# A change to a kernel

A Trainium2 kernel in raw Bass for eight cores. Each change is traced through the code before it is run; then its result is given, and at the end why.

## The inputs

From the reference program:

~~~python
kernel_name = 'mk_seq_preln_d1_jaxref_1024_35d2e1'
def setup_inputs(seed: int = 0):
    np.random.seed(seed)
    _w = jnp.asarray
    def _L0_attn_setup():
        import jax, jax.numpy as jnp
        import numpy as np
        EMBED = 1024
        N_HEAD = 16
        HEAD_DIM = EMBED // N_HEAD
        key = jax.random.key(seed)
        ks = jax.random.split(key, 9)
        def xavier(k, shape, fan_in, fan_out):
            bound = float(np.sqrt(6.0 / (fan_in + fan_out)))
            return jax.random.uniform(k, shape, jnp.float32, -bound, bound)
        x = jax.random.normal(ks[0], (4, 2048, EMBED), jnp.float32)
        wq = xavier(ks[1], (N_HEAD, EMBED, HEAD_DIM), EMBED, HEAD_DIM)
        wk = xavier(ks[2], (N_HEAD, EMBED, HEAD_DIM), EMBED, HEAD_DIM)
        wv = xavier(ks[3], (N_HEAD, EMBED, HEAD_DIM), EMBED, HEAD_DIM)
        bq = jnp.zeros((N_HEAD, 1, HEAD_DIM), jnp.float32)
        bk = jnp.zeros((N_HEAD, 1, HEAD_DIM), jnp.float32)
        bv = jnp.zeros((N_HEAD, 1, HEAD_DIM), jnp.float32)
        bnd = 1.0 / float(np.sqrt(EMBED))
        wo = jax.random.uniform(ks[4], (EMBED, EMBED), jnp.float32, -bnd, bnd)
        bo = jax.random.uniform(ks[5], (EMBED,), jnp.float32, -bnd, bnd)
        return {'x': x, 'wq': wq, 'bq': bq, 'wk': wk, 'bk': bk, 'wv': wv, 'bv': bv, 'wo': wo, 'bo': bo}
    _L0_attn_in = _L0_attn_setup()
    def _L0_ffn_setup():
        import jax, jax.numpy as jnp
        import numpy as np
        D_IN, D_HID = (1024, 4096)
        def _ternary(key, shape):
            return jax.random.randint(key, shape, -1, 2).astype(jnp.float32)
        def _tlin(x, w, s):
            return jnp.einsum('bsi,oi->bso', x, w) * s
        key = jax.random.key(seed)
        ks = jax.random.split(key, 12)
        inv = lambda fan: 1.0 / np.sqrt(fan).astype(np.float32)
        return {'x': jax.random.normal(ks[0], (4, 2048, D_IN), dtype=jnp.float32), 'w1_w': _ternary(ks[1], (D_HID, D_IN)), 'w1_s': jax.random.uniform(ks[2], (D_HID,), dtype=jnp.float32) * inv(D_IN), 'w2_w': _ternary(ks[3], (D_HID, D_IN)), 'w2_s': jax.random.uniform(ks[4], (D_HID,), dtype=jnp.float32) * inv(D_IN), 'h1_w': _ternary(ks[5], (D_HID, D_HID)), 'h1_s': jax.random.uniform(ks[6], (D_HID,), dtype=jnp.float32) * inv(D_HID), 'h2_w': _ternary(ks[7], (D_HID, D_HID)), 'h2_s': jax.random.uniform(ks[8], (D_HID,), dtype=jnp.float32) * inv(D_HID), 'w3_w': _ternary(ks[9], (D_IN, D_HID)), 'w3_s': jax.random.uniform(ks[10], (D_IN,), dtype=jnp.float32) * inv(D_HID)}
    _L0_ffn_in = _L0_ffn_setup()
    _d = {
        "L0_attn_x": _L0_attn_in["x"],
        "L0_attn_wq": _L0_attn_in["wq"],
        "L0_attn_bq": _L0_attn_in["bq"],
        "L0_attn_wk": _L0_attn_in["wk"],
        "L0_attn_bk": _L0_attn_in["bk"],
        "L0_attn_wv": _L0_attn_in["wv"],
        "L0_attn_bv": _L0_attn_in["bv"],
        "L0_attn_wo": _L0_attn_in["wo"],
        "L0_attn_bo": _L0_attn_in["bo"],
        "L0_ffn_w1_w": _L0_ffn_in["w1_w"],
        "L0_ffn_w1_s": _L0_ffn_in["w1_s"],
        "L0_ffn_w2_w": _L0_ffn_in["w2_w"],
        "L0_ffn_w2_s": _L0_ffn_in["w2_s"],
        "L0_ffn_h1_w": _L0_ffn_in["h1_w"],
        "L0_ffn_h1_s": _L0_ffn_in["h1_s"],
        "L0_ffn_h2_w": _L0_ffn_in["h2_w"],
        "L0_ffn_h2_s": _L0_ffn_in["h2_s"],
        "L0_ffn_w3_w": _L0_ffn_in["w3_w"],
        "L0_ffn_w3_s": _L0_ffn_in["w3_s"],
    }
    _x0 = _d["L0_attn_x"]
    _d["L0_attn_x"] = jax.random.normal(jax.random.fold_in(jax.random.key(seed), 1), (8, 2048, 1024), dtype=_x0.dtype)
    del _x0
    return _d
~~~

## The kernel

This version passes the check below. Parts that the changes do not touch are left out, as marked.

~~~python
import numpy as np
from contextlib import ExitStack
import concourse.bass as bass
import concourse.mybir as mybir
from concourse.bass_utils import run_bass_kernel_spmd
F32 = mybir.dt.float32
BF16 = mybir.dt.bfloat16
AF = mybir.ActivationFunctionType
ALU = mybir.AluOpType
AX = mybir.AxisListType
B, S, D, H, E, HID = 8, 2048, 1024, 16, 64, 4096
KD = D // 128
KH = HID // 128
NPAIR = H // 2
# ... lines 15 to 18 left out
AR = {
# ... lines 20 to 47 left out
    "ones2":   (177568, 4),
    "bqs":     (177600, 32),
    "bks":     (177632, 32),
    "cneg":    (177664, 32),
    "mats_lo": (0,      114688),
    "raw":     (114688, 32768),
# ... lines 54 to 62 stand in the diff
def build_nc():
    nc = bass.Bass("TRN2", target_bir_lowering=False)
    xst = nc.dram_tensor("xst", [128, KD * S], F32, kind="ExternalInput").ap()
    wq_d = nc.dram_tensor("wq", [128, 8192], F32, kind="ExternalInput").ap()
    wk_d = nc.dram_tensor("wk", [128, 8192], F32, kind="ExternalInput").ap()
    wv_d = nc.dram_tensor("wv", [128, 8192], F32, kind="ExternalInput").ap()
    wo_d = nc.dram_tensor("wo", [128, 8192], F32, kind="ExternalInput").ap()
    bq_d = nc.dram_tensor("bq", [128, 8], F32, kind="ExternalInput").ap()
    bk_d = nc.dram_tensor("bk", [128, 8], F32, kind="ExternalInput").ap()
    bv_d = nc.dram_tensor("bvr", [1, 1024], F32, kind="ExternalInput").ap()
    bo_d = nc.dram_tensor("bo", [128, 8], F32, kind="ExternalInput").ap()
    w1_d = nc.dram_tensor("w1", [KH, 128, KD * 128], F32, kind="ExternalInput").ap()
    w2_d = nc.dram_tensor("w2", [KH, 128, KD * 128], F32, kind="ExternalInput").ap()
    h1_d = nc.dram_tensor("h1", [KH, 128, KH * 128], F32, kind="ExternalInput").ap()
    h2_d = nc.dram_tensor("h2", [KH, 128, KH * 128], F32, kind="ExternalInput").ap()
    w3_d = nc.dram_tensor("w3", [KD, 128, KH * 128], F32, kind="ExternalInput").ap()
    s1_d = nc.dram_tensor("s1", [128, KH], F32, kind="ExternalInput").ap()
    s2_d = nc.dram_tensor("s2", [128, KH], F32, kind="ExternalInput").ap()
    sh1_d = nc.dram_tensor("sh1", [128, KH], F32, kind="ExternalInput").ap()
    sh2_d = nc.dram_tensor("sh2", [128, KH], F32, kind="ExternalInput").ap()
    s3_d = nc.dram_tensor("s3", [128, KD], F32, kind="ExternalInput").ap()
# ... lines 84 to 90 stand in the diff
    sp = np.zeros((16, NPAIR * 128), np.float32)
    for j in range(NPAIR):
        sp[2 * j, j * 128: j * 128 + 64] = 1.0
        sp[2 * j + 1, j * 128 + 64: j * 128 + 128] = 1.0
    selpair_c = nc.inline_tensor(sp, "selpair_c").ap()
    bo_sb = nc.alloc_sbuf_tensor("bo_sb", [128, 8], F32)[:]
# ... lines 97 to 104 left out
    def arena(name, shape, dtype, as_name=None):
        off, sz = AR[name]
        esz = 2 if dtype == BF16 else 4
        nbytes = int(np.prod(shape[1:])) * esz
        assert nbytes <= sz, (name, nbytes, sz)
        return nc.alloc_sbuf_tensor_at(as_name or name, shape, dtype,
                                       offset=arena_base + off)[:]
# ... lines 112 to 142 left out
    sqbf2 = arena("sqbf2", [128, 2 * S], BF16)
    rowbuf2 = arena("rowbuf2", [1, 2 * S], F32)
    raw = arena("raw", [128, 2 * 8192], BF16)
    wsum = arena("wsum", [128, 5 * 2048], BF16)
    c1buf = arena("c1buf", [128, 512], F32)
# ... lines 148 to 156 stand in the diff
    x2r = [nc.alloc_sbuf_tensor_at("x2r%d" % s, [128, 2048], F32,
                                   offset=arena_base + MOFF[s])[:] for s in range(9)]
    ostg = [nc.alloc_sbuf_tensor_at("ostg%d" % s, [128, 2048], F32,
                                    offset=arena_base + MOFF[s] + 8192)[:] for s in range(9)]
    n = {"v": 0, "sc": 0, "pe": 0, "exp": 0, "att": 0, "scx": 0, "dcp": 0}
    es = ExitStack()
    with es:
# ... lines 164 to 279 left out
        with nc.Block() as blk:
# ... lines 281 to 297 left out
            def _(sy):
                sy.dma_start(xbuf, xst).then_inc(s_x, 16)
                sy.dma_start(ones_sb, ones_c).then_inc(s_const, 16)
                sy.dma_start(onescol_sb, onescol_c).then_inc(s_const, 16)
# ... lines 302 to 346 left out
        ):
# ... lines 348 to 408 left out
            def emit_att(t, I, c, exp_wait=False):
# ... lines 410 to 416 left out
                elif I == 1 and c == 0:
# ... lines 418 to 431 left out
            with nc.Block() as blk:
                def emit_evac_one(v, j, w, hh):
                    v.wait_ge(s_pe, proj_pe[(j, w, hh)])
                    dst = q_sb if w == "q" else k_sb
                    bias = bqs if w == "q" else bks
                    v.wait_ge(s_v, n["v"])
                    v.tensor_scalar(
                        dst[:, j * S + hh * 1024: j * S + (hh + 1) * 1024],
# ... lines 440 to 466 left out
                def v_reduce(v, pe_val, col):
# ... lines 468 to 470 left out
                    v.reduce_max(crow[0:1, col:col + 1], ps_x[0:1, 0:1024],
                                 axis=AX.X).then_inc(s_xe, 1)
# ... lines 473 to 549 left out
                for j in range(NPAIR):
# ... lines 551 to 558 left out
                    for qq in range(4):
                        I = I0 + qq
                        @blk.tensor
                        def _(t, j=j, qq=qq, I=I, jn=jn, have_next=have_next):
# ... lines 563 to 572 left out
                            elif qq == 1 and have_next:
                                side[1] = [("qn", jn, 0)]
                                side[3] = [("qn", jn, 1)]
                            elif qq == 2 and have_next:
                                side[1] = [("kn", jn, 0)]
                                side[3] = [("kn", jn, 1)]
                            elif qq == 3 and have_next:
                                side[1] = [("cr", jn)]
                            for c in range(TC):
# ... lines 582 to 586 left out
                                for item in side.get(c, ()):
                                    kind = item[0]
                                    if kind == "v":
                                        emit_vchunk(t, item[1])
                                    elif kind == "proj":
                                        emit_proj(t, item[1], item[2], item[3])
                                    elif kind == "qn":
                                        qn_pe[(item[1], item[2])] = emit_norm(
                                            t, item[1], item[2], s2q_val[item[1]])
                                    elif kind == "kn":
# ... lines 597 to 606 left out
                        def _(v, j=j, qq=qq, I=I, jn=jn, have_next=have_next):
                            if qq == 0:
# ... lines 609 to 631 left out
                                elif have_next:
# ... lines 633 to 637 left out
                            elif qq == 1 and have_next:
                                c_qn_V(v, jn)
                            elif qq == 2 and have_next:
                                c_kn_V(v, jn)
                            elif qq == 3 and have_next:
# ... lines 643 to 677 left out
                    def _(sy, j=j, I0=I0):
                        if j == 0:
                            sy.wait_ge(s_vt, TC)
                            sy.dma_start(selpair_sb, selpair_c).then_inc(s_const, 16)
                        for qq in range(4):
                            I = I0 + qq
                            jj, qqq = ILIST[I]
                            for kk, row in ((2 * I, 2 * jj), (2 * I + 1, 2 * jj + 1)):
                                sy.wait_ge(s_v, dtmp_vals[kk])
                                if kk >= 2:
                                    sy.wait_ge(sdd[kk % 2], 16 * (kk // 2))
                                sy.dma_start(
# ... lines 690 to 724 left out
        with nc.psum_tensor("ps_sxb", [1, S], F32) as ps_sxb:
            with nc.psum_tensor("ps_wo", [128, 2 * 1024], F32) as ps_wo:
                with nc.Block() as blk:
# ... lines 728 to 731 left out
                    def _(sy):
                        for m in range(KD):
                            if m >= 2:
                                sy.wait_ge(s_v, v0 + 2 * (m - 1))
                            sy.dma_start(xrb[:, (m % 2) * S:(m % 2) * S + S],
# ... lines 737 to 787 left out
                    def _(sy):
                        for m in range(KD):
                            sy.wait_ge(s_v, v0 + 2 * m + 2)
                            sy.dma_start(x2hbm[:, m * S:(m + 1) * S],
# ... lines 792 to 843 left out
        NP = 16
        NP3 = KD // 2
        worder = [m for i in range(NP) for m in (i, i + NP)]
        stages = []
        free = [7, 8]
        cur = dict(zip(("B11", "B22", "T1", "T3", "T4", "T6", "T7"), range(7)))
        g0 = 0
# ... lines 851 to 858 stand in the diff
                g0 += NP
            stages.append(("w3", hf, dict(cur), list(free), None, g0))
            g0 += NP3
        GH = 2 * NP + NP3
        xn = [mats[7], mats[stages[3][3][0]]]
        xr_o = [stages[3][3][1], stages[7][3][1]]
        lsrc = {"h1": h1_d, "h2": h2_d, "w3": w3_d}
        lsc = {"h1": sh1_sb, "h2": sh2_sb}
        psrc = []
        for lay, hf, ins_, fr, nxt, gb in stages:
            if lay in ("h1", "h2"):
# ... lines 870 to 877 stand in the diff
        def ablk(g, name):
            o = (g % 2) * 8192 + {"A11": 0, "A12": 1, "A21": 2, "A22": 3}[name] * 2048
            return raw[:, o:o + 2048]
# ... lines 881 to 896 stand in the diff
                o = (g % 2) * 2048 + {"Y": 0, "Z": 1, "X": 2, "W": 3}[name] * 512
                return ps_f[:, o:o + 512]
            def half(c, which):
                o = (c % 2) * 2048 + which * 1024
                return ps_f[:, o:o + 1024]
            with nc.Block() as blk:
# ... lines 903 to 907 left out
                def _(g):
                    def top(p):
                        lay, r0, r1 = psrc[p]
                        if p >= 2:
                            g.wait_ge(sem["m3"], p - 1)
                            g.wait_ge(sem["S5"], p - 1)
                            g.wait_ge(sem["S1"], p - 1)
# ... lines 915 to 918 left out
                    def bot(p, after_w12=None):
                        lay, r0, r1 = psrc[p]
                        if p >= 2:
                            g.wait_ge(sem["m4"], p - 1)
                            g.wait_ge(sem["S2"], p - 1)
                            g.wait_ge(sem["S1"], p - 1)
                            g.wait_ge(sem["S6"], p - 1)
                            g.wait_ge(sem["S7"], p - 1)
                        if after_w12 is not None:
# ... lines 928 to 940 left out
                    for hf in range(2):
                        pg = hf * GH
                        if hf == 1:
                            top(pg)
                            bot(pg)
                            g.wait_ge(sem["m4"], pg)
                            g.wait_ge(sem["S2"], pg)
                            g.wait_ge(sem["S1"], pg)
# ... lines 949 to 958 left out
                        bot(pg + 1, (hf + 1) * 2 * NP)
                        for p in range(pg + 2, pg + GH):
                            top(p)
                            bot(p)
                @blk.sync
# ... lines 964 to 1019 stand in the diff
                def _(t):
                    t.wait_ge(s_v, vrows)
                    for hf in range(2):
                        ins = None
                        for nn in range(2):
# ... lines 1025 to 1032 left out
                    def product(dst, wt, mat, start, done, kwait=None):
                        ins = None
                        for k in range(NP):
                            if k == NP - 1 and kwait is not None:
                                t.wait_ge(*kwait)
                            ins = t.matmul(dst, wt[:, k * 128:(k + 1) * 128],
                                           mat[:, k * 512:(k + 1) * 512],
# ... lines 1040 to 1046 stand in the diff
                                c = hf * 2 * NP + q
                                if hf == 0 and q < 2:
                                    t.wait_ge(s_v, vnh[q])
                                if hf == 1 and q == 0:
                                    t.wait_ge(sem["xn1"], 16)
                                if hf == 1 and q < 2:
                                    for w in ("b12", "b21", "b22", "b11"):
                                        t.wait_ge(sem[w], GH - 1 + q)
                                for second in range(2):
# ... lines 1056 to 1061 left out
                                    for k in range(KD):
                                        for nn in range(2):
                                            ins = t.matmul(
                                                half(c, second)[:, nn * 512:(nn + 1) * 512],
                                                wt[:, k * 128:(k + 1) * 128],
                                                xn[hf][:, k * 1024 + nn * 512: k * 1024 + (nn + 1) * 512],
                                                start=(k == 0), stop=(k == KD - 1))
# ... lines 1069 to 1127 stand in the diff
                def _(sc):
                    sc.wait_ge(s_x2st, 16 * KD)
                    for lay, hf, mi, fr, nxt, gb in stages:
                        if lay == "w12":
                            for q in range(2 * NP):
# ... lines 1133 to 1137 left out
                                if hf == 1 and q < 2:
                                    sc.wait_ge(sem["b11"], GH)
                                    sc.wait_ge(sem["b22"], GH)
                                sc.activation(silu_t[c % 2], half(c, 0), AF.Silu,
                                              scale=s1_sb[:, m:m + 1]).then_inc(sem["silu"], 1)
                            continue
                        for i in range(NP3 if lay == "w3" else NP):
                            g = gb + i
                            sc.wait_ge(sem["m5"], g + 1)
                            if lay == "h1" and i == 0:
                                sc.wait_ge(sem["gate"], (hf + 1) * 2 * NP)
                            if g >= 1:
                                sc.wait_ge(sem["b11"], g)
                            sc.activation(c1buf, bank(g, "Y"), AF.Copy).then_inc(sem["y5"], 1)
# ... lines 1152 to 1163 stand in the diff
                            sc.activation(b21t, bank(g, "Z"), AF.Gelu,
                                          scale=ssb[:, i + NP:i + NP + 1]).then_inc(sem["b21"], 1)
                            if lay == "h1" and i == 0:
                                if hf == 0:
                                    sc.wait_ge(sem["xsp"], 16)
                                else:
                                    for w in ("o12", "o21", "o22", "o11"):
                                        sc.wait_ge(sem[w], 16 * NP3)
                            sc.wait_ge(sem["c22"], g + 1)
                            sc.activation(mats[nxt["B22"]][:, i * 512:(i + 1) * 512], c2buf, AF.Gelu,
                                          scale=ssb[:, i + NP:i + NP + 1]).then_inc(sem["b22"], 1)
                            sc.wait_ge(sem["c11"], g + 1)
                            sc.activation(mats[nxt["B11"]][:, i * 512:(i + 1) * 512], c1buf, AF.Gelu,
                                          scale=ssb[:, i:i + 1]).then_inc(sem["b11"], 1)
                @blk.vector
                def _(v):
                    for hf in range(2):
# ... lines 1181 to 1183 left out
                        for k in range(KD):
                            xk = mats[7 + hf][:, k * 1024:(k + 1) * 1024]
# ... lines 1186 to 1192 left out
                    def sums_52(g):
                        wait_top(g)
                        if g >= 1:
                            v.wait_ge(sem["m5"], g)
                        v.tensor_add(ssum("S5"), ablk(g, "A11"), ablk(g, "A12")).then_inc(sem["S5"], 1)
                        wait_bot(g)
                        if g >= 1:
                            v.wait_ge(sem["m2"], g)
                        v.tensor_add(ssum("S2"), ablk(g, "A21"), ablk(g, "A22")).then_inc(sem["S2"], 1)
                    def sum_1(g):
                        if g >= 1:
                            v.wait_ge(sem["m1"], g)
                        v.tensor_add(ssum("S1"), ablk(g, "A11"), ablk(g, "A22")).then_inc(sem["S1"], 1)
                    def sums_67(g):
                        if g >= 1:
                            v.wait_ge(sem["m6"], g)
                        v.tensor_sub(ssum("S6"), ablk(g, "A21"), ablk(g, "A11")).then_inc(sem["S6"], 1)
# ... lines 1210 to 1216 stand in the diff
                                c = hf * 2 * NP + q
# ... lines 1218 to 1233 stand in the diff
                                v.scalar_tensor_tensor(
                                    d1, half(c, 1)[:, 512:1024], s2_sb[:, m:m + 1],
                                    silu_t[c % 2][:, 512:1024], ALU.mult, ALU.mult
                                ).then_inc(sem["gate"], 1)
                                if lo:
                                    continue
                                v.wait_ge(sem["gate"], c + 1)
                                b11 = mats[mi["B11"]][:, ks]
                                b22 = mats[mi["B22"]][:, ks]
                                v.tensor_sub(mats[mi["T3"]][:, ks], b12t, b22).then_inc(sem["t12"], 1)
                                v.tensor_sub(mats[mi["T4"]][:, ks], b21t, b11).then_inc(sem["t12"], 1)
                                v.tensor_add(mats[mi["T1"]][:, ks], b11, b22).then_inc(sem["t12"], 1)
                                v.tensor_add(mats[mi["T6"]][:, ks], b11, b12t).then_inc(sem["t12"], 1)
                                v.tensor_add(mats[mi["T7"]][:, ks], b21t, b22).then_inc(sem["t12"], 1)
                                if i == NP - 4:
                                    sums_52(hf * GH)
                                    sum_1(hf * GH)
                                    sums_67(hf * GH)
                            continue
                        np_ = NP3 if lay == "w3" else NP
                        if lay == "w3":
                            xo = fr[1]
                        for i in range(np_):
                            g = gb + i
                            more = g + 1 < 2 * GH and g + 1 != GH
# ... lines 1259 to 1269 stand in the diff
                                v.scalar_tensor_tensor(
# ... lines 1271 to 1289 stand in the diff
                            v.wait_ge(sem["ca"], g + 1)
                            v.wait_ge(sem["b12"], g + 1)
# ... lines 1292 to 1302 stand in the diff
                            v.wait_ge(sem["b21"], g + 1)
# ... lines 1304 to 1337 stand in the diff
    x = np.asarray(ins["L0_attn_x"], np.float32)
    def stage_w(wmat):
        WT = np.ascontiguousarray(np.asarray(wmat, np.float32).T)
        kin, kout = WT.shape
        KC, MT = kin // 128, kout // 128
# ... lines 1343 to 1353 left out
    woT = np.ascontiguousarray(np.asarray(ins["L0_attn_wo"], np.float32).T)
# ... lines 1355 to 1363 left out
    bo_st = np.ascontiguousarray(np.asarray(ins["L0_attn_bo"], np.float32).reshape(KD, 128).T)
# ... lines 1365 to 1369 left out
    s1_st = np.ascontiguousarray(np.asarray(ins["L0_ffn_w1_s"], np.float32).reshape(KH, 128).T)
    s2_st = np.ascontiguousarray(np.asarray(ins["L0_ffn_w2_s"], np.float32).reshape(KH, 128).T)
    sh1_st = np.ascontiguousarray(np.asarray(ins["L0_ffn_h1_s"], np.float32).reshape(KH, 128).T)
    sh2_st = np.ascontiguousarray(np.asarray(ins["L0_ffn_h2_s"], np.float32).reshape(KH, 128).T)
    s3_st = np.ascontiguousarray(np.asarray(ins["L0_ffn_w3_s"], np.float32).reshape(KD, 128).T)
    nc = build_nc()
    in_maps = []
    for c in range(B):
        xc = np.ascontiguousarray(
            x[c].T.reshape(KD, 128, S).transpose(1, 0, 2).reshape(128, KD * S))
        in_maps.append({
            "xst": xc, "wq": wq_st, "wk": wk_st, "wv": wv_st, "wo": wo_st,
            "bq": bq_st, "bk": bk_st, "bvr": bv_st, "bo": bo_st,
            "w1": w1_st, "w2": w2_st, "h1": h1_st, "h2": h2_st, "w3": w3_st,
# ... lines 1384 to 1387 left out
    for c in range(B):
        o = np.asarray(res.results[c]["out_fm"], np.float32)
        outs.append(o.reshape(128, KD, S).transpose(1, 0, 2).reshape(D, S).T)
    return np.ascontiguousarray(np.stack(outs, 0))
~~~

## The check

Each version is built for the chip and then run in the instruction-level simulator with its race detector on. The run must end, and the outputs must be finite and agree with the reference within bounds. A version can fail by a data race, a semaphore race, a deadlock, NaN or inf, wrong values, a read of memory that it has not written, or a refusal by the build. The simulator fills memory that was never written with NaN and refuses most reads of bytes that still belong to an earlier tile.

## Change 1, to the kernel above

~~~diff
--- before.py
+++ after.py
@@ -54,9 +54,7 @@
     "wsum":    (147456, 20480),
     "c1buf":   (167936, 2048),
     "c2buf":   (169984, 2048),
-    "b12t":    (172032, 1024),
-    "b21t":    (173056, 1024),
-    "tstage":  (174080, 5120),
+    "btile":   (172032, 4096),
     "act_bf":  (179200, 32768),
 }
 ARENA_SIZE = 211968
@@ -84,7 +82,7 @@
     out_fm = nc.dram_tensor("out_fm", [128, KD * S], F32, kind="ExternalOutput").ap()
     x2hbm = nc.dram_tensor("x2hbm", [128, KD * S], F32, kind="Internal").ap()
     xn1d = nc.dram_tensor("xn1d", [128, KD * THALF], BF16, kind="Internal").ap()
-    tsp = [nc.dram_tensor("tsp%d" % b, [5, 128, 15 * 512], BF16, kind="Internal").ap()
+    bsp = [nc.dram_tensor("bsp%d" % b, [2, 128, 15 * 512], BF16, kind="Internal").ap()
            for b in range(4)]
     ones_c = nc.inline_tensor(np.ones((1, 128), np.float32), "ones_c").ap()
     onescol_c = nc.inline_tensor(np.ones((128, 1), np.float32), "onescol_c").ap()
@@ -148,9 +146,7 @@
     c2buf = arena("c2buf", [128, 512], F32)
     silu_t = [arena("c1buf", [128, 1024], BF16, "silu0"),
               arena("c2buf", [128, 1024], BF16, "silu1")]
-    b12t = arena("b12t", [128, 512], BF16)
-    b21t = arena("b21t", [128, 512], BF16)
-    tstage = arena("tstage", [128, 5 * 512], BF16)
+    btile = arena("btile", [128, 2 * 1024], BF16)
     MOFF = [s * 16384 for s in range(7)] + [AR["act_bf"][0], AR["act_bf"][0] + 16384]
     mats = [nc.alloc_sbuf_tensor_at("mat%d" % s, [128, 8192], BF16,
                                     offset=arena_base + MOFF[s])[:] for s in range(9)]
@@ -851,8 +847,8 @@
         for hf in range(2):
             stages.append(("w12", hf, dict(cur), list(free), None, None))
             for lay in ("h1", "h2"):
-                nxt = {"B11": free[0], "B22": free[1], "T3": cur["B22"], "T4": cur["B11"],
-                       "T1": cur["T3"], "T6": cur["T4"], "T7": cur["T1"]}
+                nxt = {"B11": free[0], "B22": free[1], "T1": cur["T1"], "T3": cur["T3"],
+                       "T4": cur["T4"], "T6": cur["B22"], "T7": cur["B11"]}
                 stages.append((lay, hf, dict(cur), list(free), nxt, g0))
                 free = [cur["T6"], cur["T7"]]
                 cur = nxt
@@ -870,8 +866,6 @@
                 psrc += [(lay, i, i + NP) for i in range(NP)]
             elif lay == "w3":
                 psrc += [(lay, i, i + NP3) for i in range(NP3)]
-        TN = {"T3": 0, "T7": 1, "T1": 2, "T4": 3, "T6": 4}
-        LOADS = ("T3", "T4", "T1", "T6", "T7")
         SN = {"S5": 0, "S2": 1, "S1": 2, "S6": 3, "S7": 4}
         def ssum(name):
             return wsum[:, SN[name] * 2048:(SN[name] + 1) * 2048]
@@ -881,16 +875,19 @@
         def wslot(idx):
             o = 8192 + 4096 + (idx % 4) * 1024
             return raw[:, o:o + 1024]
-        def tidx(lay, hf, i):
-            return hf * 2 * NP + (NP if lay == "h2" else 0) + i
+        def pt(p):
+            o = (p % 2) * 1024
+            return btile[:, o:o + 512], btile[:, o + 512:o + 1024]
+        def bound(lay, hf):
+            return None if lay is None else hf * 2 + (1 if lay == "h2" else 0)
         sem = {}
         for nm in ("w1", "w2", "m5", "m2", "m3", "m4", "m1", "m6", "m7",
                    "silu", "y5", "b12", "b21", "b22", "b11",
                    "gate", "t12", "T", "s", "x1s", "ca", "c22", "cb", "c11",
                    "S5", "S2", "S1", "S6", "S7",
                    "top0", "top1", "bot0", "bot1", "wl0", "wl1", "wl2", "wl3",
-                   "sp", "tlT3", "tlT4", "tlT1", "tlT6", "tlT7",
-                   "xsp", "xn1", "xr", "o12", "o21", "o22", "o11"):
+                   "sp", "ldB12", "ldB21", "bkT1", "bkT3", "bkT4", "bkT6", "bkT7",
+                   "xsp", "xn1", "xr12", "xr21", "xr22", "xr11", "o12", "o21", "o22", "o11"):
             sem[nm] = es.enter_context(nc.semaphore("f_" + nm))
         with nc.psum_tensor("ps_f", [128, 4096], F32) as ps_f:
             def bank(g, name):
@@ -964,56 +961,49 @@
                 def _(sy):
                     sy.wait_ge(s_v, vnh[1])
                     sy.dma_start(xn1d, mats[8]).then_inc(sem["xsp"], 16)
-                    lb = -1
                     nsp = 0
                     for lay, hf, mi, fr, nxt, gb in stages:
                         if lay in ("h1", "h2"):
-                            lb += 1
+                            lb = bound(lay, hf)
                             for i in range(NP - 1):
-                                sy.wait_ge(sem["T"], 5 * (tidx(lay, hf, i) + 1))
+                                sy.wait_ge(sem["b12"], gb + i + 1)
+                                sy.wait_ge(sem["b21"], gb + i + 1)
+                                o = ((gb + i) % 2) * 1024
                                 sy.dma_start(
-                                    tsp[lb].rearrange("t p c -> p t c")[:, :, i * 512:(i + 1) * 512],
-                                    tstage.rearrange("p (t c) -> p t c", t=5)
+                                    bsp[lb].rearrange("t p c -> p t c")[:, :, i * 512:(i + 1) * 512],
+                                    btile[:, o:o + 1024].rearrange("p (t c) -> p t c", t=2)
                                 ).then_inc(sem["sp"], 16)
                                 nsp += 1
-                            gl = gb + NP
-                            freed = {"T3": "m5", "T4": "m2", "T1": "m3", "T6": "m4", "T7": "m1"}
-                            for t in LOADS:
-                                sy.wait_ge(sem["sp"], 16 * nsp)
-                                sy.wait_ge(sem[freed[t]], gl)
-                                sy.dma_start(mats[nxt[t]][:, 0:8 * 512],
-                                             tsp[lb][TN[t]][:, 0:8 * 512]
-                                             ).then_inc(sem["tl" + t], 16)
-                                sy.dma_start(mats[nxt[t]][:, 8 * 512:15 * 512],
-                                             tsp[lb][TN[t]][:, 8 * 512:15 * 512]
-                                             ).then_inc(sem["tl" + t], 16)
+                            sy.wait_ge(sem["sp"], 16 * nsp)
+                            sy.wait_ge(sem["m5"], gb + NP)
+                            sy.dma_start(mats[nxt["T6"]][:, 0:15 * 512], bsp[lb][0]
+                                         ).then_inc(sem["ldB12"], 16)
+                            sy.wait_ge(sem["m2"], gb + NP)
+                            sy.dma_start(mats[nxt["T7"]][:, 0:15 * 512], bsp[lb][1]
+                                         ).then_inc(sem["ldB21"], 16)
                         elif lay == "w3":
                             xo = fr[1]
+                            pieces = (("12", 0, 1), ("21", 1, 0), ("22", 1, 1), ("11", 0, 0))
+                            def load_x2(i, w, r, nn):
+                                o = (i + r * NP3) * S + hf * 1024 + nn * 512
+                                p = (2 * r + nn) * 512
+                                sy.dma_start(x2r[xo][:, p:p + 512], x2hbm[:, o:o + 512]
+                                             ).then_inc(sem["xr" + w], 16)
+                            sy.wait_ge(sem["m7"], gb)
+                            for w, r, nn in pieces:
+                                load_x2(0, w, r, nn)
+                            if hf == 0:
+                                sy.wait_ge(sem["xsp"], 16)
+                                sy.dma_start(xn[1], xn1d).then_inc(sem["xn1"], 16)
                             for i in range(NP3):
-                                gg = gb + i
-                                if i == 0:
-                                    sy.wait_ge(sem["m7"], gg)
-                                else:
-                                    for w in ("b12", "b21", "b22", "b11"):
-                                        sy.wait_ge(sem[w], gg)
-                                for r in range(2):
-                                    m = i + r * NP3
-                                    sy.dma_start(
-                                        x2r[xo][:, r * 1024:(r + 1) * 1024],
-                                        x2hbm[:, m * S + hf * 1024: m * S + hf * 1024 + 1024]
-                                    ).then_inc(sem["xr"], 16)
-                                if i == 0 and hf == 0:
-                                    sy.wait_ge(sem["xsp"], 16)
-                                    sy.dma_start(xn[1], xn1d).then_inc(sem["xn1"], 16)
-                                for w, r, nn in (("b12", 0, 1), ("b21", 1, 0),
-                                                 ("b22", 1, 1), ("b11", 0, 0)):
-                                    m = i + r * NP3
-                                    sy.wait_ge(sem[w], gg + 1)
-                                    o = m * S + hf * 1024 + nn * 512
-                                    sy.dma_start(
-                                        out_fm[:, o:o + 512],
-                                        ostg[xo][:, (2 * r + nn) * 512:(2 * r + nn + 1) * 512]
-                                    ).then_inc(sem["o" + w[1:]], 16)
+                                for w, r, nn in pieces:
+                                    sy.wait_ge(sem["b" + w], gb + i + 1)
+                                    o = (i + r * NP3) * S + hf * 1024 + nn * 512
+                                    p = (2 * r + nn) * 512
+                                    sy.dma_start(out_fm[:, o:o + 512], ostg[xo][:, p:p + 512]
+                                                 ).then_inc(sem["o" + w], 16)
+                                    if i + 1 < NP3:
+                                        load_x2(i + 1, w, r, nn)
                     for w in ("o12", "o21", "o22", "o11"):
                         sy.wait_ge(sem[w], 16 * 2 * NP3)
                 @blk.tensor
@@ -1040,7 +1030,6 @@
                                            start=(start and k == 0), stop=(k == NP - 1),
                                            skip_group_check=not start)
                         ins.then_inc(sem[done], 1)
-                    ntl = 0
                     for lay, hf, mi, fr, nxt, gb in stages:
                         if lay == "w12":
                             for q in range(2 * NP):
@@ -1069,59 +1058,54 @@
                                     ins.then_inc(sem["w2" if second else "w1"], 1)
                             continue
                         np_ = NP3 if lay == "w3" else NP
-                        loaded = lay != "h1"
-                        if loaded:
-                            ntl += 1
+                        lb = bound({"h2": "h1", "w3": "h2"}.get(lay), hf)
                         for i in range(np_):
                             g = gb + i
-                            first = i == 0
-                            tfirst = tidx("h2" if lay == "h2" else "h1", hf, 0)
-                            if lay == "w3":
-                                tfirst = tidx("h2", hf, NP)
+                            first = i == 0 and lay != "h1"
                             if lay == "h1" and i < 2:
                                 t.wait_ge(sem["silu"], (hf + 1) * 2 * NP - 1 + i)
                                 t.wait_ge(sem["gate"], (hf + 1) * 2 * NP - 1 + i)
-                            if first and not loaded:
+                            if lay == "h1" and i == 0:
                                 t.wait_ge(sem["t12"], 5 * NP * (hf + 1))
                             if g >= 2:
                                 t.wait_ge(sem["b12"], g - 1)
                                 t.wait_ge(sem["c22"], g - 1)
                             t.wait_ge(sem["S5"], g + 1)
-                            if first and loaded:
+                            if first:
                                 t.wait_ge(sem["b22"], g - 1)
                             product(bank(g, "Y"), ssum("S5"), mats[mi["B22"]], True, "m5",
-                                    (sem["b22"], g) if first and loaded else None)
+                                    (sem["b22"], g) if first else None)
                             if g >= 2:
                                 t.wait_ge(sem["b21"], g - 1)
                                 t.wait_ge(sem["c11"], g - 1)
                             t.wait_ge(sem["S2"], g + 1)
-                            if first and loaded:
+                            if first:
                                 t.wait_ge(sem["b11"], g - 1)
                             product(bank(g, "Z"), ssum("S2"), mats[mi["B11"]], True, "m2",
-                                    (sem["b11"], g) if first and loaded else None)
+                                    (sem["b11"], g) if first else None)
+                            t.wait_ge(sem["S1"], g + 1)
+                            if first:
+                                t.wait_ge(sem["bkT1"], lb + 1)
+                            product(bank(g, "X"), ssum("S1"), mats[mi["T1"]], True, "m1",
+                                    (sem["T"], 5 * (lb + 1)) if first else None)
                             t.wait_ge(sem["top%d" % (g % 2)], 16 * (g // 2 + 1))
                             t.wait_ge(sem["y5"], g + 1)
-                            if first and loaded:
-                                t.wait_ge(sem["tlT3"], 32 * ntl)
-                                t.wait_ge(sem["T"], 5 * tfirst)
+                            if first:
+                                t.wait_ge(sem["bkT3"], lb + 1)
                             product(bank(g, "Y"), ablk(g, "A11"), mats[mi["T3"]], False, "m3")
                             t.wait_ge(sem["bot%d" % (g % 2)], 16 * (g // 2 + 1))
                             t.wait_ge(sem["s"], g + 1)
-                            if first and loaded:
-                                t.wait_ge(sem["tlT4"], 32 * ntl)
+                            if first:
+                                t.wait_ge(sem["bkT4"], lb + 1)
                             product(bank(g, "Z"), ablk(g, "A22"), mats[mi["T4"]], False, "m4")
-                            t.wait_ge(sem["S1"], g + 1)
-                            if first and loaded:
-                                t.wait_ge(sem["tlT1"], 32 * ntl)
-                            product(bank(g, "X"), ssum("S1"), mats[mi["T1"]], True, "m1")
                             t.wait_ge(sem["S6"], g + 1)
-                            if first and loaded:
-                                t.wait_ge(sem["tlT6"], 32 * ntl)
+                            if first:
+                                t.wait_ge(sem["bkT6"], lb + 1)
                             product(bank(g, "W"), ssum("S6"), mats[mi["T6"]], True, "m6")
                             t.wait_ge(sem["S7"], g + 1)
                             t.wait_ge(sem["x1s"], g + 1)
-                            if first and loaded:
-                                t.wait_ge(sem["tlT7"], 32 * ntl)
+                            if first:
+                                t.wait_ge(sem["bkT7"], lb + 1)
                             product(bank(g, "X"), ssum("S7"), mats[mi["T7"]], False, "m7")
                 n["pe"] += 2
                 @blk.scalar
@@ -1152,12 +1136,16 @@
                             if lay == "w3":
                                 continue
                             ssb = lsc[lay]
-                            tg = tidx(lay, hf, i)
+                            b12t, b21t = pt(g)
+                            lb = bound(lay, hf)
                             sc.wait_ge(sem["m3"], g + 1)
-                            if i == 0 and lay == "h1":
+                            if i < 2 and lay == "h1":
                                 sc.wait_ge(sem["t12"], 5 * NP * (hf + 1))
-                            if tg >= 1:
-                                sc.wait_ge(sem["T"], 5 * tg)
+                            elif i < 2:
+                                sc.wait_ge(sem["sp"], 16 * (NP - 1) * lb)
+                                sc.wait_ge(sem["T"], 5 * lb)
+                            else:
+                                sc.wait_ge(sem["sp"], 16 * ((NP - 1) * lb + i - 1))
                             sc.activation(b12t, bank(g, "Y"), AF.Gelu,
                                           scale=ssb[:, i:i + 1]).then_inc(sem["b12"], 1)
                             sc.wait_ge(sem["m4"], g + 1)
@@ -1210,7 +1198,6 @@
                         if g >= 1:
                             v.wait_ge(sem["m7"], g)
                         v.tensor_sub(ssum("S7"), ablk(g, "A12"), ablk(g, "A22")).then_inc(sem["S7"], 1)
-                    nxr = 0
                     for lay, hf, mi, fr, nxt, gb in stages:
                         if lay == "w12":
                             for q in range(2 * NP):
@@ -1218,16 +1205,18 @@
                                 m = worder[q]
                                 i = q // 2
                                 lo = m < NP
+                                b12t, b21t = pt(i)
                                 v.wait_ge(sem["w2"], c + 1)
                                 v.wait_ge(sem["silu"], c + 1)
                                 ks = slice(i * 512, (i + 1) * 512)
                                 d0 = mats[mi["B11"]][:, ks] if lo else b21t
                                 d1 = b12t if lo else mats[mi["B22"]][:, ks]
-                                if q >= 2:
-                                    v.wait_ge(sem["t12"], 5 * (hf * NP + i))
+                                if q >= 4:
+                                    v.wait_ge(sem["t12"], 5 * (hf * NP + i - 1))
                                 if hf == 1 and q == 0:
                                     v.wait_ge(sem["m7"], GH)
-                                    v.wait_ge(sem["T"], 5 * 2 * NP)
+                                    v.wait_ge(sem["T"], 5 * 2)
+                                    v.wait_ge(sem["sp"], 16 * 2 * (NP - 1))
                                 v.scalar_tensor_tensor(
                                     d0, half(c, 1)[:, 0:512], s2_sb[:, m:m + 1],
                                     silu_t[c % 2][:, 0:512], ALU.mult, ALU.mult)
@@ -1259,11 +1248,27 @@
                             v.wait_ge(sem["m2"], g + 1)
                             v.wait_ge(sem["y5"], g + 1)
                             v.tensor_add(c1buf, bank(g, "Z"), c1buf).then_inc(sem["s"], 1)
+                            if i == 0 and lay != "h1":
+                                kb = slice(0, 15 * 512)
+                                lbp = bound({"h2": "h1", "w3": "h2"}[lay], hf)
+                                v.wait_ge(sem["bkT3"], lbp + 1)
+                                v.tensor_add(mats[mi["T6"]][:, kb], mats[mi["T6"]][:, kb],
+                                             mats[mi["B11"]][:, kb]).then_inc(sem["bkT6"], 1)
+                                v.wait_ge(sem["bkT4"], lbp + 1)
+                                v.tensor_add(mats[mi["T7"]][:, kb], mats[mi["T7"]][:, kb],
+                                             mats[mi["B22"]][:, kb]).then_inc(sem["bkT7"], 1)
                             if more:
                                 sums_52(g + 1)
+                            v.wait_ge(sem["m1"], g + 1)
+                            v.wait_ge(sem["s"], g + 1)
+                            if g >= 1:
+                                v.wait_ge(sem["b22"], g)
+                            v.tensor_sub(c2buf, bank(g, "X"), c1buf).then_inc(sem["x1s"], 1)
+                            if more:
+                                sum_1(g + 1)
                             if lay == "w3":
-                                v.wait_ge(sem["xr"], 32 * (hf * NP3 + i + 1))
                                 no = hf * NP3 + i
+                                v.wait_ge(sem["xr12"], 16 * (no + 1))
                                 v.wait_ge(sem["m3"], g + 1)
                                 if no >= 1:
                                     v.wait_ge(sem["o12"], 16 * no)
@@ -1271,19 +1276,24 @@
                                     ostg[xo][:, 512:1024], bank(g, "Y"), s3_sb[:, i:i + 1],
                                     x2r[xo][:, 512:1024], ALU.mult, ALU.add).then_inc(sem["b12"], 1)
                                 v.wait_ge(sem["m4"], g + 1)
+                                v.wait_ge(sem["xr21"], 16 * (no + 1))
                                 if no >= 1:
                                     v.wait_ge(sem["o21"], 16 * no)
                                 v.scalar_tensor_tensor(
                                     ostg[xo][:, 1024:1536], bank(g, "Z"),
                                     s3_sb[:, i + NP3:i + NP3 + 1],
                                     x2r[xo][:, 1024:1536], ALU.mult, ALU.add).then_inc(sem["b21"], 1)
-                            v.wait_ge(sem["m1"], g + 1)
-                            v.wait_ge(sem["s"], g + 1)
-                            if g >= 1:
-                                v.wait_ge(sem["b22"], g)
-                            v.tensor_sub(c2buf, bank(g, "X"), c1buf).then_inc(sem["x1s"], 1)
-                            if more:
-                                sum_1(g + 1)
+                            else:
+                                lb = bound(lay, hf)
+                                kb = slice(0, 15 * 512)
+                                if i == NP - 1:
+                                    v.wait_ge(sem["b11"], g)
+                                    v.tensor_add(mats[nxt["T1"]][:, kb], mats[nxt["B11"]][:, kb],
+                                                 mats[nxt["B22"]][:, kb]).then_inc(sem["bkT1"], 1)
+                                    v.wait_ge(sem["ldB12"], 16 * (lb + 1))
+                                    v.wait_ge(sem["m3"], g + 1)
+                                    v.tensor_sub(mats[nxt["T3"]][:, kb], mats[nxt["T6"]][:, kb],
+                                                 mats[nxt["B22"]][:, kb]).then_inc(sem["bkT3"], 1)
                             v.wait_ge(sem["m6"], g + 1)
                             v.wait_ge(sem["x1s"], g + 1)
                             v.tensor_add(c2buf, bank(g, "W"), c2buf).then_inc(sem["ca"], 1)
@@ -1292,11 +1302,17 @@
                             v.tensor_add(c2buf, bank(g, "Y"), c2buf).then_inc(sem["c22"], 1)
                             if lay == "w3":
                                 v.wait_ge(sem["c22"], g + 1)
+                                v.wait_ge(sem["xr22"], 16 * (no + 1))
                                 if no >= 1:
                                     v.wait_ge(sem["o22"], 16 * no)
                                 v.scalar_tensor_tensor(
                                     ostg[xo][:, 1536:2048], c2buf, s3_sb[:, i + NP3:i + NP3 + 1],
                                     x2r[xo][:, 1536:2048], ALU.mult, ALU.add).then_inc(sem["b22"], 1)
+                            if lay != "w3" and i == NP - 1:
+                                v.wait_ge(sem["ldB21"], 16 * (lb + 1))
+                                v.wait_ge(sem["m4"], g + 1)
+                                v.tensor_sub(mats[nxt["T4"]][:, kb], mats[nxt["T7"]][:, kb],
+                                             mats[nxt["B11"]][:, kb]).then_inc(sem["bkT4"], 1)
                             v.wait_ge(sem["m7"], g + 1)
                             v.tensor_sub(c1buf, bank(g, "X"), c1buf).then_inc(sem["cb"], 1)
                             v.wait_ge(sem["cb"], g + 1)
@@ -1304,34 +1320,26 @@
                             v.tensor_add(c1buf, bank(g, "Z"), c1buf).then_inc(sem["c11"], 1)
                             if lay == "w3":
                                 v.wait_ge(sem["c11"], g + 1)
+                                v.wait_ge(sem["xr11"], 16 * (no + 1))
                                 if no >= 1:
                                     v.wait_ge(sem["o11"], 16 * no)
                                 v.scalar_tensor_tensor(
                                     ostg[xo][:, 0:512], c1buf, s3_sb[:, i:i + 1],
                                     x2r[xo][:, 0:512], ALU.mult, ALU.add).then_inc(sem["b11"], 1)
-                                if more:
-                                    sums_67(g + 1)
-                                continue
-                            tg = tidx(lay, hf, i)
-                            ks = slice(i * 512, (i + 1) * 512)
-                            b11 = mats[nxt["B11"]][:, ks]
-                            b22 = mats[nxt["B22"]][:, ks]
-                            if i < NP - 1:
-                                dst = {t: tstage[:, TN[t] * 512:(TN[t] + 1) * 512] for t in TN}
-                            else:
-                                dst = {t: mats[nxt[t]][:, ks] for t in TN}
-                            nsp = (tg // NP) * (NP - 1) + i
-                            if i < NP - 1 and nsp >= 1:
-                                v.wait_ge(sem["sp"], 16 * nsp)
-                            v.wait_ge(sem["b22"], g + 1)
-                            v.tensor_sub(dst["T3"], b12t, b22).then_inc(sem["T"], 1)
-                            v.tensor_add(dst["T7"], b21t, b22).then_inc(sem["T"], 1)
                             if more:
                                 sums_67(g + 1)
-                            v.wait_ge(sem["b11"], g + 1)
-                            v.tensor_add(dst["T1"], b11, b22).then_inc(sem["T"], 1)
-                            v.tensor_sub(dst["T4"], b21t, b11).then_inc(sem["T"], 1)
-                            v.tensor_add(dst["T6"], b11, b12t).then_inc(sem["T"], 1)
+                            if lay != "w3" and i == NP - 1:
+                                ks = slice(i * 512, (i + 1) * 512)
+                                b12t, b21t = pt(g)
+                                b11 = mats[nxt["B11"]][:, ks]
+                                b22 = mats[nxt["B22"]][:, ks]
+                                v.wait_ge(sem["b22"], g + 1)
+                                v.wait_ge(sem["b11"], g + 1)
+                                v.tensor_add(mats[nxt["T1"]][:, ks], b11, b22).then_inc(sem["T"], 1)
+                                v.tensor_sub(mats[nxt["T3"]][:, ks], b12t, b22).then_inc(sem["T"], 1)
+                                v.tensor_sub(mats[nxt["T4"]][:, ks], b21t, b11).then_inc(sem["T"], 1)
+                                v.tensor_add(mats[nxt["T6"]][:, ks], b11, b12t).then_inc(sem["T"], 1)
+                                v.tensor_add(mats[nxt["T7"]][:, ks], b21t, b22).then_inc(sem["T"], 1)
     return nc
 def kernel(**inputs):
     ins = inputs
~~~

### Trace

1. The hunks, in order.
- AR: `b12t`, `b21t`, `tstage` go; `btile` (172032, 4096) comes.
- DRAM: `tsp` (5 planes) becomes `bsp` (2 planes).
- SBUF: `btile` is [128, 2048] BF16.
- `nxt`: T1, T3, T4 keep their slots; T6 takes the old B22 slot, T7 the old B11 slot.
- Helpers: `TN`, `LOADS`, `tidx` go; `pt(p)` and `bound` come.
- Semaphores: `tl*` and `xr` go; `ldB12`, `ldB21`, `bkT*`, four `xr*` come.
- Sync: spills b12/b21 per i, loads each back once, and splits the w3 loads into pieces.
- PE: m1 moves before m3; first-trip waits change.
- ACT: new waits before the b12 write.
- DVE, w12: `pt(i)` and looser t12 waits.
- DVE, h/w3: bulk `bkT*` adds, x1s moved up, T blocks kept only for i = 15.

2. Space and names. `btile` ends at 172032 + 4096 = 176128, below `ones2` at 177568. One `pt` slot is 1024 elements, two slots 2048, as allocated. Each `bsp` plane is 15*512 wide, and i runs 0..14. These fit.

3. Slots. Start: B11=0, B22=1, T1=2, T3=3, T4=4, T6=5, T7=6, free [7, 8]. After h1: B11=7, B22=8, T6=1, T7=0, free [5, 6]. After h2: B11=5, B22=6, T6=8, T7=7, free [1, 0]. w3 of hf 0 uses xo=0, and `xn[1]` is mats[1]. h1 of hf 1 gives B11=1, B22=0, T6=6, T7=5; its write of slot 0 waits for the four `o*` semaphores. No live matrix shares a slot.

4. Does the load of B12 overwrite a matrix still in use? It goes to the old B22 slot, which PE reads in m5; `sy.wait_ge(sem["m5"], gb + NP)` covers all sixteen. In h2 the first-trip bkT7 also reads that slot; PE waits bkT7 before m7 of that trip, and the last m5 is later on PE. The old B11 slot is symmetric through m2 and bkT6. Closed.

5. The algebra. The load puts B12 into T6's slot. bkT3 makes T3 = B12 - B22, and bkT6, after `v.wait_ge(sem["bkT3"], lbp + 1)`, adds B11. bkT4 and bkT7 do the same for B21. T1 = B11 + B22. These are the former sums over columns 0..14; the i = 15 block comes from `pt(g)` after b12, b21, b22 and b11 are all ≥ g + 1. Values hold.

6. Are the in-place writes ordered after their readers? bkT1 follows m1 ≥ g+1, waited on for x1s; bkT3 waits m3 ≥ g+1, bkT4 waits m4 ≥ g+1. Inputs: `v.wait_ge(sem["b11"], g)` covers B11 for i ≤ 14, and the x1s wait on b22 ≥ g covers B22. The i = 15 block of T6 and T7 lies outside the loaded columns 0:7680.

7. m1 before m3. X has parity g%2, and PE's wait on c11 ≥ g-1 comes before m1, so X of g-2 has been read by cb. S1 is made by `sum_1(g)` earlier on DVE. m7 still waits x1s. X, Y, Z and W are separate banks, so no new bank conflict.

8. Could the first trips deadlock? For h2, g=16: m1 waits bkT1 and T ≥ 5, both issued by DVE in trip 15. bkT3 there needs ldB12, which needs spills 0..14 and m5 ≥ 16, none of them behind DVE's bulk work. PE of trip 15 needs from DVE before that point only s, S-sums, x1s and, from trip 13, c22 and c11, which precede it. bkT4 comes after c22 and needs only ldB21 and m4. No cycle.

9. The w3 pieces. `load_x2(i+1, w…)` follows the wait on `b w` ≥ gb+i+1, and that DVE op waited `xr w` ≥ 16*(no+1). So each `xr` semaphore has one load in flight. Each `o` semaphore likewise: the next store needs a DVE write that waited `o` ≥ 16*no. Closed.

10. The w12 tile reuse. At q=4, i=2, slot 0 is rewritten after t12 ≥ 5*(hf*16+1), which is the end of i=0's readers. For hf 1, q=0 waits T ≥ 10 and sp ≥ 480, all of the earlier spills. Closed.

11. The spill semaphore. Sync does, per i, `sy.wait_ge(sem["b12"], gb + i + 1)`, the same for b21, then `sy.dma_start(bsp…, btile…).then_inc(sem["sp"], 16)`. It does not wait for the previous spill. ACT does, for i ≥ 2, `sc.wait_ge(sem["sp"], 16 * ((NP - 1) * lb + i - 1))`, then writes `b12t` in slot g%2. Trip i=2 of h1, lb=0: the wait is sp ≥ 16, meant for spill 0, the reader of slot 0.

12. Can spill 1 be in flight then? Spill 1 needs b12 ≥ 2 and b21 ≥ 2. For h1, i < 2 waits only t12, so trip 1 does not wait on spill 0. ACT reaches the i=2 wait after issuing b21 of trip 1, so spill 1 may already be issued with spill 0 unfinished. Both add to `sp`. Middle trip i=8: the wait is sp ≥ 112, spills 0..6; spill 7 needs b12 of trip 7, which waited only for spills 0..5. Spills 6 and 7 overlap. At i=15 spills 13 and 14 do.

13. Does the shared sync queue order them? The Trainium skill's DMA page says that a DMA's completions come from up to 16 engines that finish independently, that completion is not FIFO per issuing engine, and that with two DMAs in flight on one semaphore a wait can be met by the later one's early increments. So sp ≥ 16 can be met by part of spill 0 and part of spill 1. Could another wait order spill i-2 before spill i-1? b21 of trip i-1 needs m4; PE needs s and S-sums; DVE no longer waits on `sp` in h1/h2. None does.

14. Comparison with the removed code: DVE waited `sp` ≥ 16*nsp before writing the single `tstage`, so one spill was in flight. The kernel's other double-buffered DMAs split semaphores by slot: `sdd[kk % 2]`, `top0`/`top1`, `wl0`..`wl3`. The new `sp` does not. The later total wait `16 * nsp` before the load is sound, but the intermediate ACT waits are not.

15. Weighing. Space, slots, algebra, bulk adds, PE order and w3 pieces close. The fault is the wait on `sp` at i ≥ 2, which increments of two unordered spills can meet; it recurs in every h1 and h2. The resulting overwrite of a `btile` slot still being read is its consequence, and the semaphore ambiguity is met first. With spills far shorter than a trip of seven products, values would likely come out right, so the doubt is only whether the detector treats one queue's DMAs as ordered. The forecast is a semaphore race.

Verdict before the run: it fails with a semaphore race (chance of passing: 17 in 100).

### Result

The version failed with a semaphore race.

~~~text
SemaphoreRace: Activation (I-20421) waits for semaphore $157 f_sp >= 16, which can be met by SP (I-8557) (incremented it to 16) and also by SP (I-8560) (incremented it to 32): on hardware the wait may pass after either.
~~~

## Trying a fix

Steps 11 to 14 found it: `f_sp >= 16` is the Activation wait of trip i=2, meant for spill 0; the two SP increments, to 16 and 32, are likely spills 0 and 1. A repair needs one count per `btile` slot, with every waiter's total split to match.

~~~diff
--- before.py
+++ after.py
@@ -887,5 +887,5 @@
                    "S5", "S2", "S1", "S6", "S7",
                    "top0", "top1", "bot0", "bot1", "wl0", "wl1", "wl2", "wl3",
-                   "sp", "ldB12", "ldB21", "bkT1", "bkT3", "bkT4", "bkT6", "bkT7",
+                   "sp0", "sp1", "ldB12", "ldB21", "bkT1", "bkT3", "bkT4", "bkT6", "bkT7",
                    "xsp", "xn1", "xr12", "xr21", "xr22", "xr11", "o12", "o21", "o22", "o11"):
             sem[nm] = es.enter_context(nc.semaphore("f_" + nm))
@@ -962,5 +962,4 @@
                     sy.wait_ge(s_v, vnh[1])
                     sy.dma_start(xn1d, mats[8]).then_inc(sem["xsp"], 16)
-                    nsp = 0
                     for lay, hf, mi, fr, nxt, gb in stages:
                         if lay in ("h1", "h2"):
@@ -973,7 +972,7 @@
                                     bsp[lb].rearrange("t p c -> p t c")[:, :, i * 512:(i + 1) * 512],
                                     btile[:, o:o + 1024].rearrange("p (t c) -> p t c", t=2)
-                                ).then_inc(sem["sp"], 16)
-                                nsp += 1
-                            sy.wait_ge(sem["sp"], 16 * nsp)
+                                ).then_inc(sem["sp%d" % ((gb + i) % 2)], 16)
+                            sy.wait_ge(sem["sp0"], 16 * (NP // 2) * (lb + 1))
+                            sy.wait_ge(sem["sp1"], 16 * (NP // 2 - 1) * (lb + 1))
                             sy.wait_ge(sem["m5"], gb + NP)
                             sy.dma_start(mats[nxt["T6"]][:, 0:15 * 512], bsp[lb][0]
@@ -1143,8 +1142,9 @@
                                 sc.wait_ge(sem["t12"], 5 * NP * (hf + 1))
                             elif i < 2:
-                                sc.wait_ge(sem["sp"], 16 * (NP - 1) * lb)
+                                sc.wait_ge(sem["sp%d" % (g % 2)], 16 * (NP // 2 - g % 2) * lb)
                                 sc.wait_ge(sem["T"], 5 * lb)
                             else:
-                                sc.wait_ge(sem["sp"], 16 * ((NP - 1) * lb + i - 1))
+                                sc.wait_ge(sem["sp%d" % (g % 2)],
+                                           16 * ((NP // 2 - g % 2) * lb + i // 2))
                             sc.activation(b12t, bank(g, "Y"), AF.Gelu,
                                           scale=ssb[:, i:i + 1]).then_inc(sem["b12"], 1)
@@ -1217,5 +1217,6 @@
                                     v.wait_ge(sem["m7"], GH)
                                     v.wait_ge(sem["T"], 5 * 2)
-                                    v.wait_ge(sem["sp"], 16 * 2 * (NP - 1))
+                                    v.wait_ge(sem["sp0"], 16 * 2 * (NP // 2))
+                                    v.wait_ge(sem["sp1"], 16 * 2 * (NP // 2 - 1))
                                 v.scalar_tensor_tensor(
                                     d0, half(c, 1)[:, 0:512], s2_sb[:, m:m + 1],
~~~

Each h1 or h2 starts at an even g (0, 16, 36, 52), so `sp0` gains 8 spills and `sp1` gains 7. Spill i needs b12 of trip i, whose write waited for spill i-2, so each semaphore has one spill in flight. Trip 15 waits for the seventh on `sp1`, spill 13. One extra semaphore is needed. The main risk is a second fault among the bulk adds or reordered products that this race hid; a recount of their waits found none. Chance of passing: 85 in 100.

The patched version passed the check.

The run confirms that two counts, `sp0` and `sp1`, satisfy the detector, and the check found no second fault behind the race; it was not run on a chip. The patch cures the fault: each spill on a semaphore follows a wait for the one before it. It gives up nothing of the change, since neighbouring spills in different slots may still overlap. "Likely spills 0 and 1" can be firm: sync's printed block adds to `sp` only by its spills, in order.

## Why change 1 failed

The rule that decides the case comes from the message, and step 13 takes the same one from the Trainium skill's DMA page: a count that a later DMA can also supply does not show that the earlier one has landed. Before the change every spill waited for the one before it, through the single `tstage`.

A chip could be harmed: the wait could pass early and ACT overwrite a `btile` slot that spill 0 is still reading. Not run.

The trace in hindsight. The forecast was right. Steps 11 and 12 decided it, with the wait and value that were then printed, and step 13 gave the rule. Step 12's later counts hold too: trip 7 waits for 16*6 = 96, meant for spills 0..5, though the shared semaphore does not guarantee which spills landed. Step 10 closes w12 with sp ≥ 480 = 16*2*15, sound as a full total; the patched version splits it into 256 and 224. Step 15's doubt, whether the detector orders one queue's DMAs, is settled for this wait: it does not treat the two spills' increments of `f_sp` as ordered. The closures of steps 3 to 9 are supported by the patched version, which touches only the spill semaphore and its waits.

To carry over. When a single DMA staging buffer becomes two slots, check whether the completion semaphore was split too: a wait for an intermediate count is unsafe once a DMA that it does not count can add to that semaphore before the DMAs that it counts have landed.
